# A change to a kernel

A Trainium2 kernel in raw Bass. Each change is traced through the code before it is run; then its result is given, and at the end why.

## The inputs

The reference program's inputs, by name, type and shape:

~~~text
x: float32 [12500, 32]
src: int32 [200000]
dst: int32 [200000]
edge_attr3_2x32: float32 [200000, 2, 32]
edge_attr_4: float32 [200000, 4]
edge_attr_8: float32 [200000, 8]
L0_gnn_W1: float32 [32, 32]
L0_gnn_b1: float32 [32]
L0_gnn_W2s: float32 [32, 64]
L0_gnn_b2s: float32 [64]
L0_gnn_W2d: float32 [32, 64]
L0_gnn_b2d: float32 [64]
L0_gnn_attn: float32 [1, 2, 32]
L2_gnn_W1: float32 [8, 64]
L2_gnn_b1: float32 [64]
L2_gnn_W2: float32 [64, 64]
L2_gnn_b2: float32 [64]
L2_gnn_W3: float32 [64, 256]
L2_gnn_b3: float32 [256]
L2_gnn_Ws: float32 [8, 8]
L2_gnn_Wv: float32 [8, 8]
L3_gnn_w: float32 [4, 32, 32]
L3_gnn_fc_w: float32 [1, 64]
L3_gnn_fc_b: float32 [1]
L3_gnn_bias: float32 [32]
~~~

## The kernel

This version passes the check below. Parts that the changes do not touch are left out, as marked.

~~~python
import concourse.bass as bass
from concourse import mybir
from contextlib import ExitStack
F32 = mybir.dt.float32
I32 = mybir.dt.int32
BF16 = mybir.dt.bfloat16
ALU = mybir.AluOpType
ACT = mybir.ActivationFunctionType
AX = mybir.AxisListType
NODES, REAL_EDGES, FEAT = 12500, 200000, 32
EP = 128
EDGES = EP * 1568
COLS = EDGES // EP
CH = 16
PAIRS = COLS // (2 * CH)
HALF, HCOLS = EDGES // 2, COLS // 2
LISTS = 2
ROWS, PTRS = 0, 1
# ... lines 19 to 24 left out
GROUPS = CH // GR
# ... lines 26 to 31 left out
class Chain:
    def __init__(self, eng, sem):
        self.eng, self.sem, self.n = eng, sem, 0
    def link(self, ins):
        self.n += 1
        return ins.then_inc(self.sem, 1)
# ... lines 38 to 42 left out
    def join(self):
        self.eng.wait_ge(self.sem, self.n)
    def step(self, ins):
        self.link(ins)
        self.join()
# ... lines 48 to 52 left out
class Kernel:
# ... lines 54 to 56 left out
    def sem(self, name):
        if name not in self.sems:
            if name in self.free:
                self.sems[name] = self.free.pop(name)
            elif self.made < MOST_SEMS:
                self.made += 1
                self.sems[name] = self.stack.enter_context(self.nc.semaphore(f"{name}_s{self.made}"))
            else:
                self.sems[name] = self.free.pop(next(iter(self.free)))
        return self.sems[name]
    def own(self, name):
        self.owned += 1
        return self.stack.enter_context(self.nc.semaphore(f"{name}_{self.owned}"))
# ... lines 70 to 90 left out
    def wait(self, eng, who, *needs):
        ticking = False
        values = [value if isinstance(value, int) else eng.to_reg(value) for value in needs[1::2]]
        for sem, value in zip(needs[0::2], values):
            if isinstance(value, int):
                if value > 0:
                    eng.wait_ge(sem, value)
            else:
                eng.wait_ge(sem, value)
                ticking = True
        if ticking:
            eng.sem_inc(self.sem("tick_" + who), 1)
def pairs(body, first=0, end=PAIRS):
    for i in range(first, end):
        body(i)
def turns(body, first=0, end=PAIRS):
    for p in range(first, end):
        body(p, p % 2)
# ... lines 109 to 114 left out
def cols(t):
    return bass.ds(t * CH, CH)
def cols2(i):
    return bass.ds(i * (2 * CH), 2 * CH)
def build(nc, A, out):
    top = ExitStack()
    with top:
        K = Kernel(nc, top)
# ... lines 123 to 126 left out
        def sb(stack, name, shape, dt=F32):
            return stack.enter_context(nc.sbuf_tensor(once(name), shape, dt))
# ... lines 129 to 137 left out
        before = sb(top, "before", [128, 128])
# ... lines 139 to 143 left out
        src_i = sb(top, "src_i", [EP, COLS], I32)
        dst_i = sb(top, "dst_i", [EP, COLS], I32)
# ... lines 146 to 183 left out
        with ExitStack() as st:
# ... lines 185 to 192 left out
            def _(sp):
                full = (NB - 1) * NP
                sp.dma_start(x[:, 0:NB - 1, :], A["x"][0:full, :].rearrange("(b l) f -> l b f", l=NP)).then_inc(loaded, 16)
                first = [(w_first[:, 0:64], A["L0_gnn_W2s"]), (w_first[:, 64:128], A["L0_gnn_W2d"]),
# ... lines 197 to 299 left out
        def node_stage(begin, finish, n_out=FEAT, operand=None, weights=None, gather=None, normal=None, then=None, stores=None, place=None, exps=None, mend=None):
# ... lines 301 to 306 left out
            with ExitStack() as st:
# ... lines 308 to 314 left out
                spread_w, turned_ps, turned, prod = [], [], [], []
# ... lines 316 to 337 left out
                spread_in, zeroed, begun, varied, rooted, renewed, done, stored, chain_v = (K.sem(n) for n in (
# ... lines 339 to 511 left out
                self.kept, self.scanned, self.copied = K.sem("kept"), K.sem("scanned"), K.sem("copied")
# ... lines 513 to 535 left out
        class RowSums:
# ... lines 537 to 544 left out
                self.kept, self.scanned, self.copied = K.sem("kept"), K.sem("scanned"), K.sem("copied")
# ... lines 546 to 552 left out
            def mask(self, act, t, k):
                K.wait(act, "act", self.scanned, t - 1)
                flags = by_dst.cont[:, bass.ds(t * CH + 1, CH - 1)].unsqueeze(1).to_broadcast([EP, FEAT, CH - 1])
                nc.scalar.copy(self.keep[k][:, :, 1:CH], flags).then_inc(self.kept, 1)
# ... lines 557 to 561 left out
            def scan(self, dve, t, k, settle=True):
                K.wait(dve, "dve", self.kept, t + 1, self.copied, t - 1)
                flat = lambda ap: ap[:, :, :].rearrange("p f c -> p (f c)")
                nc.vector.tensor_tensor_scan(flat(self.run[k]), flat(self.keep[k]), flat(self.fresh[k]), 0.0,
                                             ALU.mult, ALU.add).then_inc(self.scanned, 1)
                if settle:
                    K.wait(dve, "dve", self.scanned, t + 1)
            def store(self, act, t, k, i):
                if k == 0:
                    K.wait(act, "act", self.scanned, t + 1, self.stored, i * 16)
                else:
                    K.wait(act, "act", self.scanned, t + 1)
                nc.scalar.copy(self.rows[:, k * CH:(k + 1) * CH, :], self.run[k][:, :, :].rearrange("p f c -> p c f")).then_inc(self.copied, 1)
                if k == 1:
                    K.wait(act, "act", self.copied, t + 1)
                    act.dma_start(self.table[:, cols2(i), :], self.rows[:, :, :]).then_inc(self.stored, 16)
            def finish(self, act):
                act.wait_ge(self.stored, 16 * PAIRS)
        class Spread:
# ... lines 581 to 598 left out
            def place(self, pool, nodes, first_rows, table_of_nodes, first_key, scattered):
# ... lines 600 to 602 left out
                pool.indirect_dma_start(self.init[:, :], None, table_of_nodes,
                                        bass.IndirectOffsetOnAxis(ap=first_key, axis=0)).then_inc(scattered, 16)
            PLACED = 16 * (NB + 1)
            def start(self):
                for k in range(2):
                    last = nc.vector.memset(self.keep[k][:, :, 0], 0.0)
                first = self.fresh[0][:, :, 0] if self.psum else self.run[1][:, :, CH]
# ... lines 610 to 630 left out
            def free(self, dve):
                nc.vector.tensor_copy(self.fresh[0][:, :, 0], self.run[0][:, :, CH]).then_inc(self.freed, 1)
        class SegmentSoftmax:
            def __init__(self, st, e, n_heads, floor):
                self.e, self.n_heads, self.floor = e, n_heads, floor
# ... lines 636 to 639 left out
                self.edge_t = sb(st, "edge_t", [n_heads, 2, EP])
                self.flags_t = sb(st, "flags_t", [n_heads, 4, EP])
                self.carry_t = sb(st, "carry_t", [n_heads, 2, EP + 1])
                self.carry = sb(st, "carry", [EP, 2, n_heads])
                self.run = sb(st, "run", [EP, n_heads, COLS])
# ... lines 645 to 652 stand in the diff
                    pe.wait_ge(self.tot_done, r + 1)
                    nc.tensor.transpose(self.turn[:, 0, 0:EP], tot[:, :, COLS - 1], ident[0:EP, 0:EP])
                    nc.tensor.transpose(self.turn[:, 1, 0:EP], tot[:, :, 0], ident[0:EP, 0:EP]).then_inc(self.turned, 1)
                    pe.wait_ge(self.scanned, r + 1)
# ... lines 657 to 670 stand in the diff
                        dve.wait_ge(*free)
                    for j in range(n_heads):
                        c.link(nc.vector.tensor_tensor_scan(tot[:, j, ::-1], flags[:, 1:COLS + 1][:, ::-1], run[:, j, ::-1], -BIG if op1 == ALU.max else 0.0, op0, ALU.max))
                    c.join()
                    dve.sem_inc(self.tot_done, 1)
                    dve.wait_ge(self.turned, r + 1)
# ... lines 677 to 684 left out
                    dve.sem_inc(self.scanned, 1)
                    dve.wait_ge(self.backed, r + 1)
                    c.step(nc.vector.tensor_copy(carry[:, :, :], back[:, :, 0:n_heads]))
                    for side, member in enumerate((neg_first, neg_last) if op1 == ALU.max else (dst_ends.first_seg, dst_ends.last_seg)):
                        for j in range(n_heads):
                            c.link(nc.vector.scalar_tensor_tensor(tot[:, j, :], member[:, :], carry[:, side, j:j + 1], tot[:, j, :], comb, op1))
                        c.join()
# ... lines 692 to 696 left out
                c.link(nc.vector.memset(same[:, COLS:], 0.0))
                for n, row in enumerate(flag_rows):
# ... lines 699 to 713 stand in the diff
                self.counts, self.block_tot, self.start_of, self.end_f = (sb(st, name, [NP, NB]) for name in (
                    "counts", "block_tot", "start_of", "end_f"))
# ... lines 716 to 721 left out
            def end(self, pe, n, counted):
# ... lines 723 to 749 left out
        class Ranks:
# ... lines 751 to 772 left out
            def chunk(self, r):
                return self.plan[r]
            def cross(self, a, b):
                return (0, (b - 1) * EP) if a == 0 else (1, (b - 2 if a == 1 else 2) * EP)
            def turn(self, pe, n, k, q):
# ... lines 778 to 780 left out
                last.then_inc(self.turned, 1)
# ... lines 782 to 796 left out
            def group(self, pe, r, k, q, last_chunk):
                n = r * GROUPS + q
                more = q < GROUPS - 1 or not known_ge(r, last_chunk)
# ... lines 800 to 830 left out
            def take_turned(self, act, n, q):
                K.wait(act, "act", self.turned, n + 1, self.ranked, n - (GROUPS - 1))
# ... lines 833 to 850 left out
            def compare(self, lo, hi, t, k, done):
                nc.vector.tensor_tensor(self.hot_lo[k][:, :, :], self.iota[:, 0:128].unsqueeze(1).to_broadcast([EP, CH, 128]),
                                        lo[:, cols(t)].unsqueeze(2).to_broadcast([EP, CH, 128]), ALU.is_equal)
                nc.vector.tensor_tensor(self.hot_hi[k][:, :, :], self.iota[:, 0:NB].unsqueeze(1).to_broadcast([EP, CH, NB]),
                                        hi[:, cols(t)].unsqueeze(2).to_broadcast([EP, CH, NB]), ALU.is_equal).then_inc(done, 1)
            def hot(self, dve, r, k):
                K.wait(dve, "dve", self.ranked, (r - 1) * GROUPS)
                self.compare(lo_s, hi_s, self.chunk(r), k, self.hots)
            def pick(self, dve, n, k, q):
                K.wait(dve, "dve", self.ranked, n + 1, self.selected, GR * n)
                for g in range(GR):
                    at = q * GR + g
                    nc.vector.scalar_tensor_tensor(self.picked[:, g, :], self.rank_ps[q % 2][:, g, :], 1.0, self.hot_hi[k][:, at, :], ALU.mult, ALU.mult,
                                                   accum_out=self.pos[k][:, at:at + 1]).then_inc(self.selected, 1)
        def chunks_of(which, first, end):
# ... lines 866 to 876 stand in the diff
        def send_columns(pool, first, end):
            for n in range(first, end):
                pool.indirect_dma_start(by_src, bass.IndirectOffsetOnAxis(ap=pos_ahead[:, n:n + 1], axis=0),
                                        ends_ahead[:, n:n + 1], None).then_inc(sent_ahead, 16)
# ... lines 881 to 896 left out
        with ExitStack() as st:
            attn = sb(st, "attn", [EP, 64])
            en = [sb(st, f"en{k}", [EP, 2 * CH, 64]) for k in range(2)]
            first_row = sb(st, "first_row", [EP, 64])
            with ExitStack() as time:
# ... lines 902 to 909 left out
                R = Ranks(time, PTRS, chunks_of(PTRS, 0, PAIRS), iota_ps)
            with ExitStack() as time:
                en_back = [sb(time, f"en_back{s}", [EP, 2 * CH, 64]) for s in range(2)]
# ... lines 913 to 915 left out
                y_top = ps(time, "y_top", [EP, 512])[:, 0:CH * HEADS0].rearrange("p (c h) -> p c h", h=HEADS0)
                ev = Spread(time, 64, ev_rows, by_dst, psum=True, init=first_row)
# ... lines 918 to 924 stand in the diff
            cleared, added, tilted, scored, hots, counted, chain_v, loaded, posed_ahead, brought, multiplied, lowered, base_kept = (
                K.sem(n) for n in ("cleared", "added", "tilted", "scored", "hots", "counted", "chain_v", "loaded", "posed_ahead",
                                   "rows_brought", "multiplied", "lowered", "base_kept"))
            block = st.enter_context(nc.Block())
            BOTH = 2 * CH * 16
# ... lines 930 to 933 left out
            def _(sp):
                sp.dma_start(attn[:, :], on_all(A["L0_gnn_attn"].rearrange("a h f -> (a h f)"), EP)).then_inc(loaded, 16)
                by_dst.load(sp)
# ... lines 937 to 944 stand in the diff
                    K.wait(pool, "pool", stored, 16 * (p - 1))
# ... lines 946 to 953 stand in the diff
                    elif p < EARLY + 4:
                        K.wait(pool, "pool", counted, 2 * PAIRS + 17 + 8 * (p - EARLY) + eighth)
                    elif 8 * (p - EARLY - 4) + eighth <= AHEAD * GROUPS:
                        K.wait(pool, "pool", R.ranked, 8 * (p - EARLY - 4) + eighth)
                pool.wait_ge(edges_in, 32)
                for p in range(EARLY):
                    body(p, p % 2)
                pool.wait_ge(cleared, 16 * PIECES)
                pool.wait_ge(N.starts, 1)
# ... lines 963 to 971 stand in the diff
                def bring(p, s):
                    K.wait(act, "act", multiplied, 2 * p - 2, stored, 16 * p + 16)
                    act.dma_start(en_back[s][:, :, :], edge_rows(en_rows)[:, cols2(p), :]).then_inc(back_in, 16)
                def bring_rows(p, s):
                    K.wait(act, "act", y_stored[s], 8 * p - 8 * s)
                    act.dma_start(r_in[s][:, :, :], own_rows_of(p)).then_inc(rows_in, 16)
                def lay_rows(t, i, s, k):
                    K.wait(act, "act", rows_in, max(2 * 16, 16 * i + 16) if isinstance(i, int) else 16 * i + 16, multiplied, t)
                    nc.scalar.copy(r_ps[:, :, :], r_in[s][:, k * CH:(k + 1) * CH, :]).then_inc(brought, 1)
# ... lines 981 to 996 left out
                act.wait_ge(R.place_out, AHEAD * GROUPS + 1)
                nc.scalar.copy(base_src[PTRS][:, :], R.place_sb[0][:, :]).then_inc(base_kept, 1)
                act.wait_ge(base_kept, 1)
                act.wait_ge(R.selected, AHEAD * CH)
                act.wait_ge(posed_ahead, AHEAD)
# ... lines 1002 to 1004 left out
                for p in range(2):
                    act.dma_start(r_in[p][:, :, :], own_rows_of(p)).then_inc(rows_in, 16)
                ev.lay(act, 0, 0, 0)
                lay_rows(0, 0, 0, 0)
                def body(i, s):
                    for k in range(2):
                        t = 2 * i + k
# ... lines 1012 to 1018 stand in the diff
                        if k == 0 and not known_ge(i, PAIRS - 1):
                            ev.load(act, "act", i + 1)
                        if more:
# ... lines 1022 to 1024 left out
                        if k:
                            K.wait(act, "act", lowered, t + 1)
                            act.dma_start(edge_rows(y_rows)[:, cols2(i), :], r_in[s][:, :, :]).then_inc(y_stored[s], 16)
                turns(body)
# ... lines 1029 to 1057 left out
            def _(dve):
# ... lines 1059 to 1071 left out
                def by_destination(i):
                    for k in range(2):
                        t = 2 * i + k
                        K.wait(dve, "dve", counted, t - 1)
                        R.compare(lo_d, hi_d, t, k, hots)
                def by_source(p, s):
                    K.wait(dve, "dve", counted, p + 2 * PAIRS)
                    R.compare(lo_s, hi_s, R.chunk(p), s, hots)
                pairs(by_destination)
                dve.wait_ge(counted, 2 * PAIRS + 1)
                N.prefix(dve, c, 0, first_dst, last_dst, has_dst, None, EDGES)
                turns(by_source)
                dve.wait_ge(counted, 3 * PAIRS + 2)
# ... lines 1085 to 1093 stand in the diff
                        r = 2 * i + k
                        if not first_chunk(r):
                            R.pick(dve, r * GROUPS - 1, 1 - k, GROUPS - 1)
                            keep(r - 1, 1 - k)
                        if not known_ge(r, AHEAD - 1):
                            R.hot(dve, r + 1, 1 - k)
                        for q in range(GROUPS - 1):
                            R.pick(dve, r * GROUPS + q, k, q)
                    c.restart()
                R.hot(dve, 0, 0)
                pairs(rank_ahead, end=AHEAD // 2)
                R.pick(dve, AHEAD * GROUPS - 1, 1, GROUPS - 1)
                keep(AHEAD - 1, 1)
# ... lines 1107 to 1109 left out
                    c.link(ins)
                c.restart()
                dve.sem_inc(ev.freed, 1)
# ... lines 1113 to 1122 stand in the diff
                        K.wait(dve, "dve", added, t + 1)
                        ev.free(dve)
                        K.wait(dve, "dve", multiplied, t + 1)
# ... lines 1126 to 1129 left out
                        nc.vector.tensor_tensor(y_heads, y_heads, y_top.unsqueeze(3).to_broadcast([EP, CH, HEADS0, FEAT]), ALU.subtract).then_inc(lowered, 1)
                        c.until(sloped)
                        weighted = c.mark(nc.vector.tensor_tensor(zw[:, :, :], zw[:, :, :], attn[:, :].unsqueeze(1).to_broadcast([EP, CH, 64]), ALU.mult))
                        c.until(weighted)
                        nc.vector.tensor_reduce(alpha[:, :, cols(t)].rearrange("p h c -> p c h"),
                                                zw[:, :, :].rearrange("p c (h f) -> p c h f", h=HEADS0), AX.X, ALU.add).then_inc(scored, 1)
                    c.restart()
                turns(body)
                dve.wait_ge(scored, 2 * PAIRS)
# ... lines 1139 to 1142 left out
        with ExitStack() as st:
# ... lines 1144 to 1157 left out
            weighted, exped, divided, added, chain_v = (
                K.sem(n) for n in ("weighted", "exped", "divided", "heads_added", "chain_v"))
# ... lines 1160 to 1162 left out
            def _(sp):
                def body(p, s):
# ... lines 1165 to 1168 left out
                        sp.dma_start(b_agg[:, :], on_all(A["L0_gnn_b1"]), allow_slow_non_contiguous=True).then_inc(agg_in, 16)
                turns(body)
# ... lines 1171 to 1178 stand in the diff
                    K.wait(pool, "pool", added, t - ZS + 1)
                    at = alpha[:, :, cols(t)].rearrange("p h c -> p c h").unsqueeze(3).to_broadcast([EP, CH, HEADS0, FEAT])
                    nc.gpsimd.tensor_tensor(heads(z[t % ZS][:, :, :]), heads(y_in[s][:, k * CH:(k + 1) * CH, :]), at, ALU.mult).then_inc(weighted, 1)
                def body(p, s):
                    for k in range(2):
                        t = 2 * p + k
# ... lines 1185 to 1191 stand in the diff
                    K.wait(pe, "pe", divided, t + 1, S.scanned, t - 1)
                    for n in range(HEADS0):
                        last = nc.tensor.matmul(S.message(k), ident[0:EP, 0:EP], z[t % ZS][:, :, n * FEAT:(n + 1) * FEAT].rearrange("p c f -> p f c"),
# ... lines 1195 to 1202 left out
            def _(act):
                def exps(t, k):
                    K.wait(act, "act", weighted, t + 1)
                    nc.scalar.activation(z[t % ZS][:, :, :], z[t % ZS][:, :, :], ACT.Exp).then_inc(exped, 1)
                def bring_on(t, k):
                    K.wait(act, "act", S.scanned, t)
                    nc.scalar.mul(so_far[k][:, :], S.run[1 - k][:, :, CH - 1], by_dst.cont[:, t * CH:t * CH + 1]).then_inc(brought_on, 1)
# ... lines 1210 to 1226 left out
            def _(dve):
# ... lines 1228 to 1233 left out
                def divide(t, k):
                    z_t = z[t % ZS]
                    K.wait(dve, "dve", exped, t + 1)
# ... lines 1237 to 1248 left out
                def body(p, s):
# ... lines 1250 to 1252 left out
                turns(body)
# ... lines 1254 to 1258 left out
        e0.close()
        ends_stack.close()
# ... lines 1261 to 1268 stand in the diff
        agg_stack = ExitStack()
        agg = sb(agg_stack, "agg", [NP, NB, FEAT])
# ... lines 1271 to 1283 left out
        def gather_rows(st):
            rows = [sb(st, f"hs{k}", [EP, CH, FEAT]) for k in range(2)]
            gathered = [K.own(f"gathered{k}") for k in range(2)]
            def gather(pool, t, k, keep_step):
                for g in range(CH):
                    if g and g % 4 == 0:
                        keep_step(g // 4)
                    pool.indirect_dma_start(rows[k][:, g, :], None, tab_h,
                                            bass.IndirectOffsetOnAxis(ap=src_i[:, t * CH + g:t * CH + g + 1], axis=0)).then_inc(gathered[k], 16)
# ... lines 1293 to 1305 left out
        with ExitStack() as st:
            rows, gathered, gather = gather_rows(st)
# ... lines 1308 to 1311 left out
            LATE_CHUNKS = PAIRS - AHEAD
            R = Ranks(st, PTRS, chunks_of(PTRS, AHEAD, PAIRS) + chunks_of(ROWS, 0, PAIRS), iota_ps, then=ROWS, after=LATE_CHUNKS)
# ... lines 1314 to 1374 left out
            def _(pool):
                for t in range(2 * PAIRS):
                    def keep_step(quarter):
                        if t < MID:
                            K.wait(pool, "pool", counted, EACH * (t - 1))
                        else:
                            K.wait(pool, "pool", R.ranked, min(GROUPS * (t - MID - 2) + quarter, GROUPS * RANKED))
# ... lines 1382 to 1384 left out
            def _(act):
                for t in range(2 * PAIRS):
# ... lines 1387 to 1394 left out
                    K.wait(act, "act", gathered[k], p * (16 * CH) + 16 * CH, S.scanned, t)
# ... lines 1396 to 1399 left out
            def _(dve):
# ... lines 1401 to 1424 left out
                c.join()
                c.link(nc.vector.tensor_reduce(w_sd[:, :, :], part[:, :, :, :], AX.X, ALU.add))
                c.link(nc.vector.tensor_copy(iota_ps, iota_row[0:EP, :]))
                c.link(nc.vector.tensor_scalar(a_src[:, :, HEADS3], node_of[:, :], 1.0, None, ALU.add))
                c.restart()
# ... lines 1430 to 1436 stand in the diff
                    K.wait(dve, "dve", laid, t + 1)
                    c.join()
# ... lines 1439 to 1441 left out
                def count(n):
                    K.wait(dve, "dve", counted, n - 1)
                    R.compare(lo_s, hi_s, 2 * n + ROWS, n % 2, hots)
                def ranks(r, k):
                    if r:
                        for q in range(2, GROUPS):
                            R.pick(dve, r * GROUPS - GROUPS + q, 1 - k, q)
# ... lines 1449 to 1474 left out
        with ExitStack() as st:
            rows, gathered, gather = gather_rows(st)
# ... lines 1477 to 1504 left out
            def _(sp):
                def body(i, s):
# ... lines 1507 to 1520 left out
            def _(pe):
# ... lines 1522 to 1549 left out
                def body(i):
# ... lines 1551 to 1564 left out
            def _(act):
# ... lines 1566 to 1592 left out
                def body(i):
                    for k in range(2):
                        t = 2 * i + k
                        more = t + 1 < 2 * PAIRS
# ... lines 1597 to 1612 left out
            def _(dve):
# ... lines 1614 to 1619 left out
                def prepare(c, t, k, i):
# ... lines 1621 to 1624 left out
                    multiplied = c.mark(nc.vector.tensor_tensor(hv1[:, :, :, :], hv, sh1(t), ALU.mult))
# ... lines 1626 to 1632 left out
                def body(i):
                    for k in range(2):
                        t = 2 * i + k
                        c, last_c = chains[k], chains[1 - k]
                        more = not known_ge(t, 2 * PAIRS - 1)
# ... lines 1638 to 1707 left out
        def mend_attention(w_out, b_out):
            wide = FEAT + 1
            heads = [wide, HEADS3, EP]
            with ExitStack() as st:
# ... lines 1712 to 1723 left out
                arranged, turned, shifted, exped, scanned, backed, mended, chain_v = (K.sem(n) for n in (
# ... lines 1725 to 1758 left out
                def _(dve):
# ... lines 1760 to 1774 left out
                    for n in range(LISTS):
# ... lines 1776 to 1783 left out
                        dve.sem_inc(shifted, 1)
                    for n in range(LISTS):
                        dve.wait_ge(exped, n + 1)
# ... lines 1787 to 1790 left out
                        dve.sem_inc(scanned, 1)
                    carried = [back[n][:, 0, 0:HEADS3 * 64].rearrange("p (h f) -> p h f", h=HEADS3)[:, :, 0:wide] for n in range(LISTS)]
                    for n in range(LISTS):
                        dve.wait_ge(backed, n + 1)
# ... lines 1795 to 1801 left out
                        dve.sem_inc(shifted, 1)
                    for n in range(LISTS):
                        dve.wait_ge(exped, LISTS + n + 1)
# ... lines 1805 to 1815 left out
                def _(pool):
                    for n in range(LISTS):
                        pool.indirect_dma_start(ends[n][:, :], None, sums3[n], bass.IndirectOffsetOnAxis(ap=endrow_src[n][:, 0:1], axis=0)).then_inc(got[n], 16)
                    for n in range(LISTS):
                        pool.wait_ge(mended, n + 1)
                        pool.wait_ge(loaded[n], 16)
                        pool.indirect_dma_start(sums3[n], bass.IndirectOffsetOnAxis(ap=endrow_src[n][:, 0:1], axis=0), fixed[n][:, :], None).then_inc(put_back[n], 16)
# ... lines 1823 to 1826 left out
        with ExitStack() as st:
            LATE_GROUP = 4
# ... lines 1829 to 1842 left out
            with ExitStack() as time:
# ... lines 1844 to 1854 left out
                late_dst = sb(time, "late_dst", [EP, LATE])
# ... lines 1856 to 1867 left out
            gathered = [K.own(f"gathered{s}") for s in range(2)]
            sent_rows = [K.own(f"sent_rows{s}") for s in range(2)]
            got_init, got_own = K.own("got_init"), K.own("got_own")
# ... lines 1871 to 1873 left out
            (taken, masked, shifted, exped, scored, used, turned, started, keyed, diags, tails_out, tails_turned, firsts,
             firsts_back, throughs, chain_v) = (K.sem(n) for n in (
                "rows_taken", "masked", "shifted", "exped", "scored", "used", "turned", "started", "keyed", "diags", "tails_out",
                "tails_turned", "firsts", "firsts_back", "throughs", "chain_v"))
            scored_list = [scored, K.sem("scored_ptrs")]
            block = st.enter_context(nc.Block())
# ... lines 1880 to 1886 stand in the diff
                    H.load(sp, "sp", p)
                sp.dma_start(ptr[:, :], by_src.rearrange("(p c) f -> p (c f)", p=EP)).then_inc(ptr_in, 16)
                sp.wait_ge(hd_placed, 16 * NB)
                turns(spread, end=MASKS)
# ... lines 1891 to 1893 left out
                turns(spread, first=MASKS)
                for s in range(2):
                    sp.wait_ge(sent_rows[s], 16 * CH * len(range(s, PAIRS, 2)))
                def body(i, s):
                    K.wait(sp, "sp", turned, 2 * i - 3, scored_list[ROWS], i - 1)
                    sp.dma_start(rows[ROWS][s][:, :, :], edge_rows(rows_src)[:, cols(i), :]).then_inc(rows_in[s], 16)
                turns(body)
            @block.gpsimd
            def _(pool):
                pool.indirect_dma_start(H.init[:, :], None, tab_h3, bass.IndirectOffsetOnAxis(ap=dst_i[:, 0:1], axis=0)).then_inc(got_init, 16)
# ... lines 1904 to 1914 left out
                for n in range(LISTS):
                    pool.indirect_dma_start(init[n][:, :], None, tab_a3, bass.IndirectOffsetOnAxis(ap=first_key[n][:, 0:1], axis=0)).then_inc(got_own, 16)
                turns(send, first=OWN)
                def body(i, s):
                    K.wait(pool, "pool", turned, 2 * i - 3 + PTRS if i > 1 else 0, scored_list[PTRS], i - 1)
                    for g in range(CH):
                        pool.indirect_dma_start(rows[PTRS][s][:, g, :], None, tab_h3,
                                                bass.IndirectOffsetOnAxis(ap=ptr[:, i * CH + g:i * CH + g + 1], axis=0)).then_inc(gathered[s], 16)
# ... lines 1923 to 1946 left out
            def _(act):
# ... lines 1948 to 1954 left out
                def rows_of_late(first, end):
                    for n in range(first, end):
                        K.wait(act, "act", late_flagged, n // LATE_GROUP + 1, late_added, n - LATE_GROUP + 1)
                        flags, made = row_flags[:, n % LATE_GROUP, :], hot_row[n % LATE_GROUP]
                        nc.scalar.mul(made[:, 0, :], flags, late_high[:, n:n + 1])
                        nc.scalar.mul(made[:, 1, :], flags, late_dst[:, n:n + 1]).then_inc(late_rows, 1)
# ... lines 1961 to 1963 left out
                def mask(i, k):
                    K.wait(act, "act", shifted, 2 * i + k - 1)
                    nc.scalar.copy(no_cont_h[k][:, :, 1:CH + 1],
                                   no_cont[k][:, cols(i)].unsqueeze(1).to_broadcast([EP, HEADS3, CH])).then_inc(masked, 1)
                def body(i, s):
                    for k in range(LISTS):
                        t = 2 * i + k
                        if k == PTRS:
                            K.wait(act, "act", gathered[s], i * (8 * CH) + (16 - 8 * s) * CH, used, t - 1)
                        else:
                            K.wait(act, "act", rows_in[s], i * 8 + (16 - 8 * s), used, t - 1)
                        nc.scalar.copy(turned_rows[k][:, :, :], rows[k][s][:, :, 0:FEAT].rearrange("p c f -> p f c")).then_inc(turned, 1)
                        K.wait(act, "act", shifted, t + 1, S.scanned, t - 1)
                        rescale = S.keep[k][:, ATT:ATT_SUMS, 1:CH + 1]
                        nc.scalar.activation(weight[k], shift[k][:, 1, :, :], ACT.Exp).then_inc(exped, 1)
                        nc.scalar.activation(rescale, shift[k][:, 0, :, :], ACT.Exp).then_inc(exped, 1)
                        if not known_ge(t, last_chunk):
                            mask(i + k, 1 - k)
                        K.wait(act, "act", exped, 2 * t + 2)
                        nc.scalar.copy(S.keep[k][:, 0:ATT, 1:CH + 1].rearrange("p (h f) c -> p h f c", h=HEADS3),
                                       rescale.unsqueeze(2).to_broadcast([EP, HEADS3, FEAT, CH])).then_inc(S.kept, 1)
# ... lines 1985 to 1987 left out
                turns(body)
# ... lines 1989 to 1991 left out
            def _(dve):
                c = Chain(dve, chain_v)
                dve.wait_ge(got_init, 16)
                for ins in H.start():
# ... lines 1996 to 2003 stand in the diff
                c.step(nc.vector.scalar_tensor_tensor(pos_late[:, :], pos_row[:, :], -float(HCOLS), pos_late[:, :], ALU.mult, ALU.add))
                c.step(nc.vector.tensor_scalar(late_high[:, :], late_dst[:, :], 1.0 / 128, 0.5 / 128 - 0.5, ALU.mult, ALU.add))
                c.step(nc.vector.tensor_scalar(late_high[:, :], late_high[:, :], NEAREST, None, ALU.add))
                c.step(nc.vector.tensor_scalar(late_high[:, :], late_high[:, :], -NEAREST, 128.0, ALU.add, ALU.mult))
                c.step(nc.vector.tensor_tensor(late_dst[:, :], late_dst[:, :], late_high[:, :], ALU.subtract))
                c.restart()
                dve.sem_inc(H.freed, 1)
                def late(first, end):
                    for n in range(first, end):
                        if n % LATE_GROUP == 0:
                            K.wait(dve, "dve", late_rows, n)
                            shape = [EP, LATE_GROUP, EP]
                            nc.vector.tensor_tensor(row_flags[:, :, :], count_up[:, 0:EP].unsqueeze(1).to_broadcast(shape),
                                                    pos_row[:, n:n + LATE_GROUP].unsqueeze(2).to_broadcast(shape), ALU.is_equal).then_inc(late_flagged, 1)
                        K.wait(dve, "dve", late_added, n - 1)
                        nc.vector.tensor_scalar(hot_col[n % 2][:, :], count_up, pos_late[:, n:n + 1], None, ALU.is_equal).then_inc(late_hot, 1)
# ... lines 2020 to 2073 left out
                dve.wait_ge(late_added, LATE)
# ... lines 2075 to 2083 left out
                def scores(i, s, k):
                    t = 2 * i + k
                    if k == PTRS:
                        K.wait(dve, "dve", gathered[s], i * (8 * CH) + (16 - 8 * s) * CH)
# ... lines 2088 to 2100 left out
                    nc.vector.tensor_tensor(shift[k][:, 0, :, :], shift[k][:, 0, :, :], now, ALU.subtract).then_inc(shifted, 1)
                def body(i, s):
# ... lines 2103 to 2210 left out
~~~

## The check

Each version is built for the chip and then run in the instruction-level simulator with its race detector on. The run must end, and the outputs must be finite and agree with the reference within bounds. A version can fail by a data race, a semaphore race, a deadlock, NaN or inf, wrong values, a read of memory that it has not written, or a refusal by the build. The simulator fills memory that was never written with NaN and refuses most reads of bytes that still belong to an earlier tile. The race detector takes semaphore waits and drains, with what follows from them, as order. Queue order serves between TensorE's matmuls and transposes, except in the row-tile case below; on another engine it does not order a compute instruction's write after an earlier compute instruction's read, whatever the distance. It also counts as data races, when nothing orders them, two engines on one PSUM bank and 32-partition quadrant, reads included; two matmuls from different row tiles of one tiling mode into one bank and quadrant; and two Pool instructions in which different Q7 cores both read or both write the same 16 partitions, the cores being counted from each operand's start partition. A wait on an engine's compute instruction covers its earlier compute instructions. Most reads of SBUF or PSUM bytes last written under another tensor's name are refused, padding included.

## Change 1, to the kernel above

~~~diff
--- before.py
+++ after.py
@@ -645,8 +645,9 @@
                 self.tot = sb(st, "tot", [EP, n_heads, COLS])
                 self.turn = ps(st, "turn", [n_heads, 2, 512])
                 self.back = ps(st, "back", [EP, 2, 512])
-                self.tot_done, self.turned, self.scanned, self.backed, self.shifted, self.exped = (K.sem(n) for n in (
-                    "tot_done", "tot_turned", "tot_scanned", "tot_backed", "tot_shifted", "tot_exped"))
+                self.tot_done, self.turned, self.scanned, self.backed, self.shifted, self.exped, self.floored, self.logged, self.inverted = (
+                    K.sem(n) for n in ("tot_done", "tot_turned", "tot_scanned", "tot_backed", "tot_shifted", "tot_exped",
+                                       "tot_floored", "tot_logged", "tot_inverted"))
             def pe(self, pe):
                 n_heads, tot, carry_t = self.n_heads, self.tot, self.carry_t
                 for r in range(2):
@@ -657,14 +658,24 @@
                     nc.tensor.transpose(self.back[:, 0, 0:n_heads], carry_t[:, 0, 0:EP], ident[0:n_heads, 0:n_heads])
                     nc.tensor.transpose(self.back[:, 1, 0:n_heads], carry_t[:, 1, 1:EP + 1], ident[0:n_heads, 0:n_heads]).then_inc(self.backed, 1)
             def act(self, act):
-                act.wait_ge(self.shifted, 1)
-                nc.scalar.activation(self.e[:, :, :], self.e[:, :, :], ACT.Exp).then_inc(self.exped, 1)
+                e, tot, run = self.e, self.tot, self.run
+                for j in range(self.n_heads):
+                    act.wait_ge(self.shifted, j + 1)
+                    nc.scalar.activation(e[:, j, :], e[:, j, :], ACT.Exp).then_inc(self.exped, 1)
+                for j in range(self.n_heads):
+                    act.wait_ge(self.floored, j + 1)
+                    nc.scalar.activation(run[:, j, :], tot[:, j, :], ACT.Ln).then_inc(self.logged, 1)
+                for j in range(self.n_heads):
+                    act.wait_ge(self.logged, j + 1)
+                    nc.scalar.activation(tot[:, j, :], run[:, j, :], ACT.Exp, scale=-1.0).then_inc(self.inverted, 1)
             def vector(self, dve, c, free):
                 e, n_heads, run, tot, turn, back = self.e, self.n_heads, self.run, self.tot, self.turn, self.back
                 edge_t, flags_t, carry_t, carry = self.edge_t, self.flags_t, self.carry_t, self.carry
                 neg_cont, neg_first, neg_last, same = self.neg_cont, self.neg_first, self.neg_last, self.same
                 def totals(r, flags, op0, op1):
                     for j in range(n_heads):
+                        if r:
+                            dve.wait_ge(self.exped, j + 1)
                         c.link(nc.vector.tensor_tensor_scan(run[:, j, :], flags[:, 0:COLS], e[:, j, :], -BIG if op1 == ALU.max else 0.0, op0, op1))
                     c.join()
                     if r == 0:
@@ -699,15 +710,18 @@
                     c.link(nc.vector.tensor_scalar(flags_t[:, n, :], row[0:n_heads, :], BIG, -BIG, ALU.mult, ALU.add))
                 c.join()
                 totals(0, neg_cont, ALU.add, ALU.max)
-                nc.vector.tensor_tensor(e[:, :, :], e[:, :, :], tot[:, :, :], ALU.subtract).then_inc(self.shifted, 1)
+                for j in range(n_heads):
+                    nc.vector.tensor_tensor(e[:, j, :], e[:, j, :], tot[:, j, :], ALU.subtract).then_inc(self.shifted, 1)
                 for n, row in enumerate(flag_rows):
                     c.link(nc.vector.tensor_copy(flags_t[:, n, :], row[0:n_heads, :]))
                 c.join()
-                dve.wait_ge(self.exped, 1)
                 totals(1, same, ALU.mult, ALU.add)
-                c.step(nc.vector.tensor_scalar(tot[:, :, :], tot[:, :, :], self.floor, None, ALU.max))
-                c.step(nc.vector.reciprocal(run[:, :, :], tot[:, :, :]))
-                c.step(nc.vector.tensor_tensor(e[:, :, :], e[:, :, :], run[:, :, :], ALU.mult))
+                for j in range(n_heads):
+                    nc.vector.tensor_scalar(tot[:, j, :], tot[:, j, :], self.floor, None, ALU.max).then_inc(self.floored, 1)
+                for j in range(n_heads):
+                    dve.wait_ge(self.inverted, j + 1)
+                    c.link(nc.vector.tensor_tensor(e[:, j, :], e[:, j, :], tot[:, j, :], ALU.mult))
+                c.join()
                 c.restart()
         class Starts:
             def __init__(self, st, banks, lists):
@@ -866,11 +880,13 @@
             return [2 * n + which for n in range(first, end)]
         w_agg = sb(top, "w1", [FEAT, FEAT])
         b_agg = sb(top, "b1", [NP, FEAT])
+        pos_late = sb(top, "pos_late", [EP, (PAIRS - 10) * CH])
         ends_stack = ExitStack()
         dst_ends = SegmentEnds(ends_stack)
         e0 = ExitStack()
         alpha = sb(e0, "alpha", [EP, HEADS0, COLS])
-        AHEAD, SENT = 14, 4
+        AHEAD, KEPT = 14, 4
+        LATE = (PAIRS - AHEAD + KEPT) * CH
         pos_ahead = sb(e0, "pos_ahead", [EP, AHEAD * CH], I32)
         ends_ahead = sb(e0, "ends_ahead", [EP, AHEAD * CH], I32)
         sent_ahead = K.own("sent_ahead")
@@ -918,7 +934,7 @@
                 r_in = [sb(time, f"r{s}", [EP, 2 * CH, 64]) for s in (1, 0)][::-1]
             with ExitStack() as time:
                 softmax = SegmentSoftmax(time, alpha, HEADS0, 1e-9)
-            gathered = [K.own(f"gathered{k}") for k in range(2)]
+            gathered, last_in = ([K.own(f"{name}{k}") for k in range(2)] for name in ("gathered", "last_in"))
             placed = K.own("placed")
             stored, back_in, rows_in = (K.sem(n) for n in ("stored", "back_in", "rows_in"))
             y_stored = [K.sem(f"y_stored{s}") for s in range(2)]
@@ -937,8 +953,8 @@
                 def body(p, s):
                     K.wait(sp, "sp", gathered[s], p * (BOTH // 2) + (BOTH // 2 if s else BOTH), stored, 16 * p)
                     sp.dma_start(edge_rows(en_rows)[:, cols2(p), :], en[s][:, :, :]).then_inc(stored, 16)
-                turns(body)
-                sp.wait_ge(stored, 16 * PAIRS)
+                turns(body, end=PAIRS - 1)
+                sp.wait_ge(stored, 16 * (PAIRS - 1))
             @block.gpsimd
             def _(pool):
                 def body(p, s):
@@ -946,8 +962,9 @@
                     for g in range(2 * CH):
                         if g % 8 == 0:
                             keep_step(p, g // 4)
+                        arrived = last_in[g // CH] if p == PAIRS - 1 else gathered[s]
                         pool.indirect_dma_start(en[s][:, g, :], None, tab_s0,
-                                                bass.IndirectOffsetOnAxis(ap=src_i[:, p * 2 * CH + g:p * 2 * CH + g + 1], axis=0)).then_inc(gathered[s], 16)
+                                                bass.IndirectOffsetOnAxis(ap=src_i[:, p * 2 * CH + g:p * 2 * CH + g + 1], axis=0)).then_inc(arrived, 16)
                 def keep_step(p, eighth):
                     if p < EARLY:
                         K.wait(pool, "pool", counted, 8 * (p - 2) + eighth - 2)
@@ -963,9 +980,6 @@
                 ev.place(pool, lambda b: f_d[:, b, :], first_dst, tab_d0, dst_i[:, 0:1], placed)
                 for p in range(EARLY, PAIRS):
                     body(p, p % 2)
-                pool.wait_ge(posed_ahead, AHEAD)
-                for t in range(SENT):
-                    send_columns(pool, t * CH, t * CH + CH)
             @block.scalar
             def _(act):
                 zeroed_pieces = 0
@@ -1012,7 +1026,7 @@
                         more = not known_ge(t, last_chunk)
                         K.wait(act, "act", added, t + 1)
                         nc.scalar.mul(fifth[:, :, :], zw[:, :, :], 0.2).then_inc(tilted, 1)
-                        if k and more:
+                        if k and i + 2 < PAIRS:
                             bring(i + 1, 1 - s)
                         if more:
                             ev.lay(act, t + 1, 1 - k, i + k)
@@ -1085,9 +1099,11 @@
                 N.prefix(dve, c, 1, first_src[PTRS], last_src[PTRS], has_src[PTRS], base_src[PTRS], HALF)
                 R.start()
                 def keep(r, k):
-                    c.link(nc.vector.tensor_copy(ends_ahead[:, cols(r)], dst_i[:, cols(R.chunk(r))]))
+                    if r >= KEPT:
+                        c.link(nc.vector.tensor_copy(ends_ahead[:, cols(r)], dst_i[:, cols(R.chunk(r))]))
                     K.wait(dve, "dve", R.selected, (r + 1) * CH)
-                    c.step(nc.vector.tensor_copy(pos_ahead[:, cols(r)], R.pos[k][:, :]))
+                    kept = pos_late if r < KEPT else pos_ahead
+                    c.step(nc.vector.tensor_copy(kept[:, cols(r)], R.pos[k][:, :]))
                     dve.sem_inc(posed_ahead, 1)
                 def rank_ahead(i):
                     for k in range(2):
@@ -1113,10 +1129,14 @@
                 def body(i, s):
                     for k in range(2):
                         t = 2 * i + k
-                        en_k, y = en_back[s][:, k * CH:(k + 1) * CH, :], r_in[s][:, k * CH:(k + 1) * CH, :]
+                        last_pair = i == PAIRS - 1
+                        en_k, y = (en if last_pair else en_back)[s][:, k * CH:(k + 1) * CH, :], r_in[s][:, k * CH:(k + 1) * CH, :]
                         y_heads = y.rearrange("p c (h f) -> p c h f", h=HEADS0)
                         ev.scan(dve, c, t, k)
-                        K.wait(dve, "dve", back_in, i * 16 + 16, scored, t)
+                        if last_pair:
+                            K.wait(dve, "dve", last_in[k], 16 * CH, scored, t)
+                        else:
+                            K.wait(dve, "dve", back_in, i * 16 + 16, scored, t)
                         nc.vector.tensor_tensor(zw[:, :, :], en_k, ev.rows(k), ALU.add).then_inc(added, 1)
                         K.wait(dve, "dve", brought, t + 1)
                         nc.vector.tensor_tensor(y, en_k, r_ps[:, :, :], ALU.mult).then_inc(multiplied, 1)
@@ -1171,8 +1191,8 @@
                 sp.wait_ge(agg_in, 32)
             @block.gpsimd
             def _(pool):
-                to_send = (AHEAD - SENT) * CH
-                sent_by = lambda t: SENT * CH + t * to_send // (2 * PAIRS)
+                to_send = (AHEAD - KEPT) * CH
+                sent_by = lambda t: KEPT * CH + t * to_send // (2 * PAIRS)
                 def weigh(t, p, s, k):
                     if k == 0:
                         K.wait(pool, "pool", rows_in[s], p * 8 + (16 - 8 * s))
@@ -1185,7 +1205,7 @@
                         weigh(t, p, s, k)
                         send_columns(pool, sent_by(t), sent_by(t + 1))
                 turns(body)
-                pool.wait_ge(sent_ahead, 16 * CH * AHEAD)
+                pool.wait_ge(sent_ahead, 16 * to_send)
             @block.tensor
             def _(pe):
                 def add_heads(t, k):
@@ -1261,8 +1281,6 @@
         a_src = sb(top, "a_src", [NP, NB, HEADS3 + 1])
         hd_placed, own_placed = K.own("hd_placed"), K.own("own_placed")
         pos_even = sb(top, "pos_even", [EP, HCOLS], I32)
-        LATE = (PAIRS - AHEAD) * CH
-        pos_late = sb(top, "pos_late", [EP, LATE])
         endrow_src = [sb(top, f"endrow_src{n}", [EP, 1], I32) for n in range(LISTS)]
         fwd_row_src = [sb(top, f"fwd_row_src{n}", [128, EP]) for n in range(LISTS)]
         fwd_all_src = [sb(top, f"fwd_all_src{n}", [128, EP]) for n in range(LISTS)]
@@ -1430,7 +1448,7 @@
                 R.start()
                 def keep(r, k):
                     K.wait(dve, "dve", R.selected, (r + 1) * CH)
-                    kept = pos_late[:, cols(r)] if r < LATE_CHUNKS else pos_even[:, cols(r - LATE_CHUNKS)]
+                    kept = pos_late[:, cols(KEPT + r)] if r < LATE_CHUNKS else pos_even[:, cols(r - LATE_CHUNKS)]
                     c.step(nc.vector.tensor_copy(kept, R.pos[k][:, :]))
                 def add_up(t, k):
                     S.carry(c, t, k)
@@ -1880,7 +1898,7 @@
             last_chunk = 2 * PAIRS - 1
             MASKS, OWN = 10, 20
             def late_by(p):
-                return min(LATE, (150 + 9 * p) // LATE_GROUP * LATE_GROUP)
+                return min(LATE, (150 + 10 * p) // LATE_GROUP * LATE_GROUP)
             @block.sync
             def _(sp):
                 def spread(p, s):
@@ -1996,8 +2014,10 @@
                     c.link(ins)
                 one = ones[0:EP, 0:1].to_broadcast([EP, HCOLS])
                 c.link(nc.vector.tensor_tensor_scan(count_up, one, one, -1.0, ALU.mult, ALU.add))
-                c.link(nc.vector.tensor_copy(late_dst[:, :].rearrange("p (n c) -> p n c", c=CH),
-                                             dst_i[:, 2 * CH * AHEAD:].rearrange("p (n w c) -> p n w c", w=LISTS, c=CH)[:, :, PTRS, :]))
+                for first, at in ((0, slice(0, KEPT)), (KEPT, slice(AHEAD, PAIRS))):
+                    n = at.stop - at.start
+                    c.link(nc.vector.tensor_copy(late_dst[:, first * CH:(first + n) * CH].rearrange("p (n c) -> p n c", c=CH),
+                                                 dst_i[:, 2 * CH * at.start:2 * CH * at.stop].rearrange("p (n w c) -> p n w c", w=LISTS, c=CH)[:, :, PTRS, :]))
                 c.step(nc.vector.tensor_scalar(pos_row[:, :], pos_late[:, :], 1.0 / HCOLS, 0.5 / HCOLS - 0.5, ALU.mult, ALU.add))
                 c.step(nc.vector.tensor_scalar(pos_row[:, :], pos_row[:, :], NEAREST, None, ALU.add))
                 c.step(nc.vector.tensor_scalar(pos_row[:, :], pos_row[:, :], -NEAREST, None, ALU.add))
~~~

### Trace

1. The hunks in diff order.
 - Softmax init: three more semaphores, `floored`, `logged`, `inverted`.
 - Softmax `act`/`vector`: per-head Exp. The reciprocal is replaced by Ln into `run` and Exp with `scale=-1.0` into `tot`.
 - `pos_late` is allocated earlier, `(PAIRS - 10) * CH` wide. `SENT` becomes `KEPT`; `LATE` grows.
 - Edge stage: two owned semaphores `last_in`. The store loop ends at `PAIRS - 1`, and the last pair's gathers signal `last_in`.
 - The early `send_columns` and their `posed_ahead` wait go; the last `bring` goes.
 - `keep` sends chunks 0 to 3 to `pos_late`. DVE reads `en` in the last pair.
 - Weighing stage: counts without the kept chunks.
 - Old `LATE`/`pos_late` are removed; the later `keep` is offset by `KEPT`; `late_by` gets a new slope; `late_dst` is filled in two pieces.

2. Softmax, first half. Each `e[:, j, :]` subtraction increments `shifted`, and ACT waits `j + 1` before its in-place Exp. In `totals(1)` DVE waits `exped` at `j + 1` before it scans `e[:, j, :]`. Could the reverse scan overwrite `tot[:, j, :]` while the subtraction still reads it on the same engine? Queue order would not suffice. All heads' `exped` waits come in the first loop, before any reverse scan, and each Exp followed `shifted`. The write is ordered after the read.

3. Softmax, second half. The corrections of `tot` end with `c.join()` inside the side loop, so the floor instruction reads finished data. Lines 692 to 696 are left out.
 ACT waits `floored` at `j + 1`, then Ln writes `run[:, j, :]`. The last printed DVE read of `run` is the reverse scan, joined before `tot_done`, hence before `floored`. Exp waits `logged` at `j + 1`, reads `run`, and writes `tot[:, j, :]`, whose floor write ACT has already waited for.
 DVE waits `inverted` at `j + 1`, then multiplies into `e[:, j, :]`. The earlier scan reads of `e` are joined. The final `c.join()` covers the multiplies before `c.restart()`. PE's reads of `tot` finish before `turned`, on which DVE waits.

4. Is exp(-ln(tot)) sound? After subtracting the segment maximum, a segment's total holds a term of about 1, and the floor is 1e-9, so Ln receives a positive finite number. The Trainium skill's ScalarE page gives `func(scale * in + bias)` with immediates allowed, SBUF operands, and one set holding both exp and ln. It also gives exp an error up to some hundred ULP, about 1e-5 relative, which is small for attention weights. The check's exact bound is not printed, but nothing here is large.

5. Width of `pos_late`. COLS = 1568, CH = 16, so PAIRS = 49. The tensor has 39 × 16 = 624 columns. `LATE = (49 - 14 + 4) * 16` = 624. Early `keep` with r = 0..3 fills columns 0 to 63. The later `keep` with r = 0..34 writes chunks 4 to 38, columns 64 to 623. No column is left unwritten, and the name is the same throughout. The tensor is on `top`, so `e0.close()` does not free it. It costs 2496 bytes in the phases before its old place; the totals there cannot be formed from the printed lines.

6. Do the positions and destinations match? `chunks_of(PTRS, ...)` gives chunk 2n + 1. The first piece of `late_dst` takes `dst_i[:, 0:128]` as 4 × 2 × 16 at PTRS, into columns 0 to 63. The second takes columns 448 to 1567, 1120 = 35 × 32, into columns 64 to 623. Pair n of the first piece is source chunk n, so it meets `pos_late` chunk n.
 `R.pos` served in `pos_ahead` as a row of `by_src`, read back as `(p c)` with p = EP. The late code splits the same number by HCOLS. Both uses agree. Late positions already rely on `by_src` holding a cleared value; the `cleared` wait remains.

7. `keep` in the edge stage. For r < 4 there is no `c.link`, only `c.step`; Chain counts its own links, so the join value follows. `posed_ahead` still rises 14 times, and ACT's `act.wait_ge(posed_ahead, AHEAD)` is met. `pos_ahead` and `ends_ahead` columns 0 to 63 stay unwritten: does anything read them? `sent_by(0)` = 64 and `sent_by(98)` = 64 + 160 = 224, so sends touch columns 64 to 223 only, all written by r = 4..13. The final wait of 16 × 160 matches 160 DMAs. The sends run in the next block, after the DVE writes.

8. Last pair in the edge stage: p = 48, s = 0. Pool waits `stored` at 16 × 47. SP issues store p only after `stored` reaches 16p, so stores do not overlap, and 752 means stores 0 to 46 have landed, store 46 being the last reader of `en[0]`. Gathers 0 to 15 give `last_in[0]` 256, gathers 16 to 31 give `last_in[1]` 256. DVE waits for `16 * CH` = 256 on `last_in[k]` before reading columns `k * CH` on. The full count of each DMA is required, as the Trainium skill's DMA page demands, and each counter holds exactly that half's DMAs. The later `y` product reads the same waited bytes.
 Nothing printed writes `en[0]` again in this block. `en` stands on `st`, outside the `time` stacks whose tensors share space.

9. Are there leftover waits on removed work? SP ends on 16 × 48 after 48 stores. The old `gathered[0]` wait for p = 48 went with its store. `bring` runs for i + 1 ≤ 47, and `bring(47)` needs `stored` at 768 = 16 × 48, which is reached. DVE's `back_in` wait for i = 47 is 768, the 48th bring. At i = 48 no `back_in` value is needed. Could there be a cycle? Pool's last body itself waits for stores only, and neither these nor Pool's earlier waits depend on the scoring of pair 48. No cycle follows. Other readers of `en_rows`, if any, are left out.

10. `late_by`: p = 0 gives 148, p = 24 gives 388, p = 47 gives 620, p = 48 gives min(624, 628) = 624. The old slope reached 560 at p = 46. Is 624 reached by the loop that calls it? The callers of `late` stand in left-out lines. If the loop's highest argument is 48 or more, all 624 are issued and `dve.wait_ge(late_added, LATE)` is met; a highest argument of 47 would leave four. `turns` runs p to 48, which fits. LATE is divisible by `LATE_GROUP`, so the groups are whole.

11. Semaphores and space. Three pooled and two owned semaphores are added; `MOST_SEMS` and the free list are left out. The chip has 256. `late_dst` grows 256 bytes. Neither settles a refusal.

12. Weighing: no printed line yields a fault. The riskiest new access is DVE's direct read of `en[0]` in pair 48, closed by `K.wait(dve, "dve", last_in[k], 16 * CH, scored, t)`. The remaining risk lies in space during the edge stage and in the unseen callers of `late_by`. The forecast is a pass.

Verdict before the run: it passes the check (chance of passing: 77 in 100).

### Result

The version passed the check. It also gave the right result on a Trainium2 chip.

## Why change 1 passed

A near version failed with a semaphore race:

~~~text
SemaphoreRace: DVE (I-15661) waits for semaphore $160 gathered0_10 >= 12544, which can be met by Pool (I-5718) (incremented it to 12304), Pool (I-5721) (incremented it to 12320), Pool (I-5724) (incremented it to 12336), Pool (I-5727) (incremented it to 12352), Pool (I-5730) (incremented it to 12368), Pool (I-5733) (incremented it to 12384), Pool (I-5736) (incremented it to 12400), Pool (I-5739) (incremented it to 12416), Pool (I-5742) (incremented it to 12432), Pool (I-5745) (incremented it to 12448), Pool (I-5748) (incremented it to 12464), Pool (I-5751) (incremented it to 12480), Pool (I-5754) (incremented it to 12496), Pool (I-5757) (incremented it to 12512), Pool (I-5760) (incremented it [cut]
~~~

From that version to this one:

~~~diff
--- before.py
+++ after.py
@@ -935,5 +935,5 @@
             with ExitStack() as time:
                 softmax = SegmentSoftmax(time, alpha, HEADS0, 1e-9)
-            gathered = [K.own(f"gathered{k}") for k in range(2)]
+            gathered, last_in = ([K.own(f"{name}{k}") for k in range(2)] for name in ("gathered", "last_in"))
             placed = K.own("placed")
             stored, back_in, rows_in = (K.sem(n) for n in ("stored", "back_in", "rows_in"))
@@ -963,6 +963,7 @@
                         if g % 8 == 0:
                             keep_step(p, g // 4)
+                        arrived = last_in[g // CH] if p == PAIRS - 1 else gathered[s]
                         pool.indirect_dma_start(en[s][:, g, :], None, tab_s0,
-                                                bass.IndirectOffsetOnAxis(ap=src_i[:, p * 2 * CH + g:p * 2 * CH + g + 1], axis=0)).then_inc(gathered[s], 16)
+                                                bass.IndirectOffsetOnAxis(ap=src_i[:, p * 2 * CH + g:p * 2 * CH + g + 1], axis=0)).then_inc(arrived, 16)
                 def keep_step(p, eighth):
                     if p < EARLY:
@@ -1134,5 +1135,5 @@
                         ev.scan(dve, c, t, k)
                         if last_pair:
-                            K.wait(dve, "dve", gathered[s], i * (BOTH // 2) + (k + 1) * (BOTH // 2), scored, t)
+                            K.wait(dve, "dve", last_in[k], 16 * CH, scored, t)
                         else:
                             K.wait(dve, "dve", back_in, i * 16 + 16, scored, t)
~~~

The riskiest change is pair 48, which DVE now reads from `en[0]` itself, one half at a time, with no store and bring between. Chunk k may be read only when its 16 gathers have landed. The passing code sends gathers 0 to 15 to `last_in[0]` and 16 to 31 to `last_in[1]`, by `last_in[g // CH]`. DVE waits for `16 * CH` = 256 on `last_in[k]`, everything that semaphore ever receives, so 256 means that all 16 have landed.

In the near version all 32 gathers incremented `gathered[0]`. Pairs 0 to 46 of slot 0 leave it at 24 × 512 = 12288. DVE waited for 12288 + 256 = 12544 at k = 0, the value in the message; 12800 at k = 1 is the full count. At 12544 only half of the increments are in, and they can come from any of the 32 DMAs. The message lists Pool increments from 12304 upward as ones that can meet the wait.

The rule is in the Trainium skill's DMA page: DMAs in flight on one semaphore can fill each other's count, so each in-flight slot needs its own. SP's waits on `gathered[s]` take the full count of a pair, and Pool refills a slot only after its store, so they stay sound. The near version on a chip is not run.

The trace in hindsight. The forecast was right. Step 8 decided it: it counted 256 for each `last_in[k]` and noted that "each counter holds exactly that half's DMAs", the very property that the near version lacked. It did not test the partial count on a shared semaphore as an alternative. Left open were other readers of `en_rows` (step 9), the callers of `late_by` (step 10), and space, the free list and `MOST_SEMS` (steps 5 and 11); those rested on left-out lines. The pass settles that all 624 late columns are served, that the build finds room, and that the Ln and Exp inverse stays within the check's bound. The chip run also gave the right result.

To carry over. When a consumer is moved to wait for part of a batch of DMAs, check that every increment the wait does not count is ordered after the wait or after the increments that it counts; a partial count on a semaphore shared by DMAs in flight does not say which have landed.
